# A change to a kernel

A Trainium2 kernel in raw Bass. Each change is traced through the code before it is run; then its result is given, and at the end why.

## The inputs

From the reference program:

~~~python
kernel_name = 'mk_conv_attn_hybrid_d4_conv_nhwc768_r4_341aa6'
~~~

The reference program's inputs, by name, type and shape:

~~~text
x: float32 [8, 16, 16, 192]
L0_conv_norm1_w: float32 [192]
L0_conv_norm1_b: float32 [192]
L0_conv_qkv_w: float32 [192, 576]
L0_conv_qkv_b: float32 [576]
L0_conv_proj_w: float32 [192, 192]
L0_conv_proj_b: float32 [192]
L0_conv_rel_pos_h: float32 [27, 16]
L0_conv_rel_pos_w: float32 [27, 16]
L0_conv_norm2_w: float32 [192]
L0_conv_norm2_b: float32 [192]
L0_conv_fc1_w: float32 [192, 768]
L0_conv_fc1_b: float32 [768]
L0_conv_fc2_w: float32 [768, 192]
L0_conv_fc2_b: float32 [192]
L1_conv_w1: float32 [2, 8, 24, 24]
L1_conv_w2: float32 [2, 8, 24, 24]
L1_conv_b1: float32 [2, 8, 24]
L1_conv_b2: float32 [2, 8, 24]
L2_attn_Wqkv: float32 [192, 576]
L2_attn_bqkv: float32 [576]
L2_attn_Wo: float32 [192, 192]
L2_attn_bo: float32 [192]
L2_attn_Wconv: float32 [12, 1, 33, 1]
L2_ffn_router_w: float32 [8, 192]
L2_ffn_w1: float32 [8, 512, 192]
L2_ffn_w2: float32 [8, 192, 512]
L3_attn_w_qkv: float32 [192, 576]
L3_attn_w_proj: float32 [192, 192]
L3_ffn_router_w: float32 [192, 8]
L3_ffn_w1: float32 [8, 192, 768]
L3_ffn_b1: float32 [8, 768]
L3_ffn_w2: float32 [8, 768, 192]
L3_ffn_b2: float32 [8, 192]
~~~

## The kernel

This version passes the check below. Parts that the changes do not touch are left out, as marked.

~~~python
import math
from contextlib import ExitStack, contextmanager
import concourse.bass as bass
from concourse import mybir
F32 = mybir.dt.float32
BF16 = mybir.dt.bfloat16
F16 = mybir.dt.float16
I32 = mybir.dt.int32
U32 = mybir.dt.uint32
ALU = mybir.AluOpType
ACT = mybir.ActivationFunctionType
AX = mybir.AxisListType
B, HH, WW, C = 8, 16, 16, 192
T = HH * WW
P = 128
NT = B * T // P
TI = T // P
NH, HD = 12, 16
CH = C // 2
# ... lines 20 to 35 left out
def rows(ap, offset, *dims):
    return bass.AP(tensor=ap.tensor, offset=offset, ap=[list(d) for d in dims])
# ... lines 38 to 44 left out
class Stage:
    def __init__(self, nc, name):
        self.nc, self.name, self.ctx, self.used = nc, name, ExitStack(), []
    def __enter__(self):
        self.ctx.__enter__()
        return self
    def __exit__(self, *e):
        left = self.ctx.__exit__(*e)
        numbers = sorted(self.used)
        first = 0
        for k in range(1, len(numbers) + 1):
            if k == len(numbers) or numbers[k] != numbers[k - 1] + 1:
                self.nc.gpsimd.sem_clear(range(numbers[first], numbers[k - 1] + 1))
                first = k
        return left
    def sb(self, name, shape, dt=F32):
        return self.ctx.enter_context(self.nc.sbuf_tensor(f"{self.name}_{name}", shape, dt))
    def ps(self, name, shape=(P, 512), dt=F32):
        return self.ctx.enter_context(self.nc.psum_tensor(f"{self.name}_{name}", list(shape), dt))
    def sem(self, name):
        sem = self.ctx.enter_context(self.nc.semaphore(f"{self.name}_{name}"))
        self.used.append(sem.num)
        return sem
    def sems(self, names):
        return [self.sem(n) for n in names.split()]
    def block(self):
        return self.ctx.enter_context(self.nc.Block())
def carve(buf, **shapes):
    tiles, at = {}, 0
# ... lines 74 to 76 left out
        tiles[name] = buf[0:prt, at:at + n].rearrange(f"p ({' '.join(names)}) -> p {' '.join(names)}", **dict(zip(names, dims)))
# ... lines 78 to 80 left out
    def __init__(self, st, transfers):
        self.transfers = transfers
        self.early_in, = st.sems("early_in")
    def start(self, sp):
        for dst, src in self.transfers:
# ... lines 86 to 89 left out
    def __init__(self, st, G, eps):
        self.nc, self.G, self.eps = st.nc, G, eps
        self.part = st.sb("stat_part", [P, 2, TI, 6])
        self.ve = st.sb("stat_ve", [P, 2, TI])
        self.exponent = st.sb("stat_exponent", [P, TI])
        self.parts_done, self.mv_done, self.pow_done, self.kept = st.sems("stat_parts stat_mv stat_pow stat_kept")
# ... lines 96 to 111 left out
        nc.gpsimd.tensor_tensor(self.G["RSTD"][:, TI * i:TI * (i + 1)], self.ve[:, u, :], self.exponent[:, :], ALU.pow).then_inc(self.kept, 1)
class Normed:
    def __init__(self, st, G, weights=None):
        self.st, self.G, self.weights = st, G, weights
        self.xn = st.sb("xn", [P, 2, TI, C])
        self.both = st.sb("xT", [CH, 2, 2 * T])
        self.xT = [self.both[:, :, u * T:(u + 1) * T] for u in range(2)]
        self.psT = [st.ps(f"psT{u}") for u in range(2)]
        self.normed, self.turned, self.xT_done, self.xT_free = st.sems("xn_done xn_turned xT_done xT_free")
# ... lines 121 to 124 left out
            nc.vector.tensor_scalar(self.xn[:, u, t, :], self.G["X"][:, bass.ds(k, 1), :].rearrange("p a c -> p (a c)"),
                                    self.G["MEAN"][:, bass.ds(k, 1)], self.G["RSTD"][:, bass.ds(k, 1)],
                                    ALU.subtract, ALU.mult).then_inc(self.normed, 1)
# ... lines 128 to 130 left out
        ps = self.psT[u][0:CH, :].rearrange("p (k n) -> p k n", k=2)
        for t in range(TI):
            for k in range(2):
                mm = nc.tensor.transpose(ps[:, k, t * P:(t + 1) * P], self.xn[:, u, t, k * CH:(k + 1) * CH], self.G["ident"][:, :])
# ... lines 135 to 138 left out
        ps = self.psT[u][0:CH, :].rearrange("p (k n) -> p k n", k=2)
# ... lines 140 to 164 left out
    def __init__(self, st, G, name, prt, dims, n=2, dmas=1, rests=()):
        self.G, self.n, self.unit = G, n, 16 * dmas
        self.p = [st.sb(f"{name}_p{u}", [prt, 3, *dims], BF16) for u in range(n)]
        self.r = [*rests, *(st.sb(f"{name}_r{u}", [prt, *dims]) for u in range(len(rests), n))]
        self.p0, self.rest, self.p1, self.p2 = st.sems(f"{name}_p0 {name}_rest {name}_p1 {name}_p2")
        self.out = [st.sem(f"{name}_out{u}") for u in range(n)]
# ... lines 171 to 206 left out
def opening(nc, G, x, w, w_conv, consts):
    with Stage(nc, "l0q") as st:
        ROWS = HB * WS
# ... lines 210 to 217 left out
        stats = LnStats(st, G, 1e-6)
# ... lines 219 to 228 left out
        ps = [psE, nm.psT[0], nm.psT[1], psQ, psK]
# ... lines 230 to 359 left out
                nc.tensor.matmul(psE[:, 0:P], G["ident"][:, :], G["ident"][:, :], start=True, stop=True)
# ... lines 361 to 425 left out
        def _(dve):
# ... lines 427 to 473 left out
            for r, a, axis in rounds:
                if r >= 2:
                    dve.wait_ge(rp.rest, FOURS * (r - 1))
                for bank in (1, 3, 4):
                    dve.wait_ge(full[bank], r + 1)
                    evacuate_rel(nc.vector.tensor_copy, bank, axis).then_inc(emptied[bank], 1)
                for u in range(FOURS):
                    rp.vector(nc, dve, columns(axis, u), *piece_of(r, u))
GQ = 4
HG = NH // GQ
MROW = 3
QR = SR + MROW
# ... lines 486 to 492 stand in the diff
        ring, lead = 4, 4
# ... lines 494 to 504 left out
        OT = st.sb("OT", [CH, 2, W2])
# ... lines 506 to 518 stand in the diff
                    yield n, s
        scored = lambda n: 0 <= n + lead < 2 * NK
        exped = lambda n: 0 <= n < 2 * NK
        def max_group(n, s):
            return n // 2 + 1 if n % 2 == 0 and s == 2 and 0 <= n // 2 + 1 < NK else None
        def pair_at(n, s, n0, s0):
            return (n - n0) // 6 if s == s0 and n >= n0 and (n - n0) % 6 == 0 and (n - n0) // 6 < NP else None
# ... lines 526 to 528 left out
        def _(sp):
            def load(k):
# ... lines 531 to 533 left out
                at = (p * 3 * C + g * GQ * HD) * W2
                term_rows(sp, QS[slot], G["qd"], at, Q_TERM, stack_in[slot])
# ... lines 536 to 541 stand in the diff
            pool.wait_ge(stats.pow_done, 1)
            for k in range(ring):
# ... lines 544 to 547 left out
            def pieces(k):
                b, g = k % 2, 4 * k
                src = nmax[b][:, :, :]
                pool.wait_ge(max_done, 8 * (k + 1))
# ... lines 552 to 567 left out
        def _(pe):
# ... lines 569 to 619 left out
                    mm = nc.tensor.transpose(psO[k % 2][:, c * P:(c + 1) * P], sums[k % 2][:, c * P:(c + 1) * P], G["ident"][:, :])
                mm.then_inc(grouped, 1)
            def turn_out(p):
# ... lines 623 to 626 left out
                for a, ps in enumerate((psA, psB)):
                    for c in range(4):
                        mm = nc.tensor.transpose(ps[0:CH, c * P:(c + 1) * P], O[p % 2][:, c, a * CH:(a + 1) * CH], G["ident"][:, :])
                    mm.then_inc(o_turned, 1)
            def project(p):
                pe.wait_ge(ot_done, 2 * (p + 1))
                for c in range(4):
                    ps = (psA, psB)[c // 2]
                    for a in range(2):
# ... lines 636 to 641 stand in the diff
            for n, s in steps():
                if scored(n):
# ... lines 644 to 650 left out
                if (k := max_group(n, s)) is not None:
                    turn_max(k)
                if (k := group_from(n, s, 3, 3)) is not None:
                    turn_group(k)
                if (p := pair_at(n, s, 9, 0)) is not None:
# ... lines 656 to 661 stand in the diff
            def exps(n, s):
                item = GQ * n + s
# ... lines 664 to 666 left out
                nc.scalar.activation(PT[n % 3][:, s, :], psST[item % 2][:, :], ACT.Exp).then_inc(exp_done, 1)
# ... lines 668 to 680 left out
            def evacuate_out(p):
                for a, ps in enumerate((psA, psB)):
# ... lines 683 to 685 left out
                    nc.scalar.activation(OT[:, a, :], ps[0:CH, :], ACT.Copy).then_inc(ot_done, 1)
            for n, s in steps():
                if exped(n):
                    exps(n, s)
                if (k := max_group(n, s)) is not None:
                    copy_max(k)
                if (k := max_group(n, s - 1)) is not None:
                    max_rows(k)
                if (k := group_from(n, s, 3, 0)) is not None:
# ... lines 695 to 700 stand in the diff
                k, u, item = n // 2, n % 2, GQ * n + s
                dve.wait_ge(s_full, item + 1)
                if u == 0 and s == 0 and k >= 2:
                    dve.wait_ge(split_done, k - 1)
                nc.vector.tensor_reduce(nmax[k % 2][:, TI * u:TI * (u + 1), s], psS[item % 2][:, :].rearrange("p (t k) -> p t k", t=TI),
                                        AX.X, ALU.max, negate=True).then_inc(max_done, 1)
            def normalise(k):
                p, g, b = k // HG, k % HG, k % 2
                dve.wait_ge(grouped, k + 1)
                if g == 0 and p >= 2:
                    dve.wait_ge(o_turned, 2 * (p - 1))
                of_heads = psO[b][:, :].rearrange("p (c h d) -> p c h d", c=4, d=32)
                nc.vector.reciprocal(inv[b][:, :, :], of_heads[:, :, :, HD]).then_inc(inverted, 1)
                dve.wait_ge(inverted, k + 1)
                nc.vector.tensor_tensor(O[p % 2][:, :, GQ * g * HD:GQ * (g + 1) * HD].rearrange("p c (h d) -> p c h d", h=GQ),
                                        of_heads[:, :, :, 0:HD], free(inv[b][:, 0, 0:1], [GQ, 4], [1, GQ], [0, HD]), ALU.mult).then_inc(norm_done, 1)
            def residual(p, a):
# ... lines 718 to 720 left out
                nc.vector.tensor_tensor(X, ps[:, 0:TI * C].rearrange("p (t c) -> p t c", t=TI), X, ALU.add).then_inc(x_added, 1)
            for n, s in steps():
                if scored(n):
                    maxima(n + lead, s)
                if (k := group_from(n, s, 4, 0)) is not None:
                    normalise(k)
                for a in range(2):
                    if (p := pair_at(n, s, 10, 1 + a)) is not None:
# ... lines 729 to 734 stand in the diff
PKP = EXT * 2
KC = 2 * T + 2 * PKP
RR = 3 * REL
RM = RR + 6
def term_rows(sp, dst, src, at, terms, sem):
    for t, piece in enumerate(terms):
        sp.dma_start(dst[t * HD:(t + 1) * HD, :, :], rows(src, at + piece * C * 2 * T, [2 * T, HD], [HD * 2 * T, GQ], [1, 2 * T])).then_inc(sem, 16)
def window_attention(nc, G, w_out, stats_eps, transfers):
    with Stage(nc, "l0a") as st:
        NP, NK = B // 2, B // 2 * HG
# ... lines 745 to 761 left out
        stats = LnStats(st, G, stats_eps)
        psS, psST, psO = [st.ps(f"psS{b}") for b in range(2)], [st.ps(f"psST{b}") for b in range(2)], [st.ps(f"psO{b}") for b in range(2)]
        psA, psB = st.ps("psA"), st.ps("psB")
        stack_in, rows_in = [st.sem(f"stack_in{k}") for k in range(ring)], [st.sem(f"rows_in{k}") for k in range(ring)]
        s_full, max_done, split, split_done, m_turned, m_copied = st.sems("s_full max_done split split_done m_turned m_copied")
        t_full, exp_done, av_done, o_copied, grouped, inverted, norm_done = st.sems("t_full exp_done av_done o_copied grouped inverted norm_done")
        o_turned, ot_done, y_full, x_added, w_in, ident_done, ones_done = st.sems("o_turned ot_done y_full x_added w_in ident_done ones_done")
# ... lines 769 to 779 left out
        def pair_at(n, s, n0, s0):
            return (n - n0) // 9 if s == s0 and n >= n0 and (n - n0) % 9 == 0 and (n - n0) // 9 < NP else None
# ... lines 782 to 784 left out
        def _(sp):
            def load(k):
# ... lines 787 to 789 left out
                at = (p * 3 * C + g * GQ * HD) * W2
# ... lines 791 to 800 left out
        def _(pool):
# ... lines 802 to 809 left out
            def pieces(k):
                b = k % 2
                src = nmax[b][:, :, :]
# ... lines 813 to 826 left out
                        nc.gpsimd.tensor_tensor(G["X"][:, :, :], G["X"][:, :, :], free(G["pb"][:, 0:1], [0, NT], [1, C]), ALU.add).then_inc(x_biased, 1)
# ... lines 828 to 917 left out
                    mm = nc.tensor.transpose(psO[k % 2][:, c * P:(c + 1) * P], sums[k % 2][:, c * P:(c + 1) * P], G["ident"][:, :])
# ... lines 919 to 926 left out
                        mm = nc.tensor.transpose(ps[0:CH, c * P:(c + 1) * P], O[p % 2][:, c, a * CH:(a + 1) * CH], G["ident"][:, :])
# ... lines 928 to 939 left out
                nc.tensor.matmul(psS[0][:, :], G["ident"][0:CH, :], G["QF"][:, 0, c * W2 % (B * T):c * W2 % (B * T) + W2], start=True, stop=True)
# ... lines 941 to 944 left out
                        nc.tensor.matmul(psB[:, 0:P], G["ident"][0:CH, :], G["QF"][:, 0, 0:P], start=True, stop=True)
# ... lines 946 to 1020 left out
            def normalise(k):
                p, g, b = k // HG, k % HG, k % 2
                dve.wait_ge(grouped, k + 1)
                if g == 0 and p >= 2:
                    dve.wait_ge(o_turned, 2 * (p - 1))
                of_heads = psO[b][:, :].rearrange("p (c h d) -> p c h d", c=4, d=32)
                nc.vector.reciprocal(inv[b][:, :, :], of_heads[:, :, :, HD]).then_inc(inverted, 1)
                dve.wait_ge(inverted, k + 1)
                nc.vector.tensor_tensor(O[p % 2][:, :, GQ * g * HD:GQ * (g + 1) * HD].rearrange("p c (h d) -> p c h d", h=GQ),
                                        of_heads[:, :, :, 0:HD], free(inv[b][:, 0, 0:1], [GQ, 4], [1, GQ], [0, HD]), ALU.mult).then_inc(norm_done, 1)
# ... lines 1031 to 1056 left out
        NP, W2 = B // 2, 2 * T
        wn, bn, W1, b1, Wd, b2 = (G["mlp"][n] for n in ("wn", "bn", "W1", "b1", "W2", "b2"))
        xn = [st.sb(f"xn{b}", [P, 4, 2 * P]) for b in range(2)]
        xT = [st.sb(f"xT{b}", [P, 2, W2]) for b in range(2)]
        hT = [st.sb(f"hT{b}", [P, MF, W2]) for b in range(2)]
        psT = [st.ps(f"psT{k}") for k in range(2)]
        psH = [st.ps(f"psH{k}") for k in range(4)]
        psY = [st.ps(f"psY{k}") for k in range(2)]
        normed, turned, xT_done, h_mm, h_done, y_full, x_added, x_biased = st.sems("normed turned xT_done h_mm h_done y_full x_added x_biased")
        xw_out, permuted, x_in = st.sems("xw_out permuted x_in")
# ... lines 1067 to 1095 left out
                        mm = nc.tensor.transpose(psT[k][:, t * P:(t + 1) * P], xn[p % 2][:, t, k * P:(k + 1) * P], G["ident"][:, :])
# ... lines 1097 to 1150 left out
                        nc.vector.tensor_scalar(xn[p % 2][:, t, dst], G["X"][:, k, src], G["MEAN"][:, k:k + 1], G["RSTD"][:, k:k + 1],
                                                ALU.subtract, ALU.mult).then_inc(normed, 1)
# ... lines 1153 to 1170 left out
def l1_afno(nc, G, w, consts, transfers):
    with Stage(nc, "l1") as st:
        NP, R = B // 2, CH + 1
# ... lines 1174 to 1180 left out
        XC, SQ, XN, XS = two("XC", [P, TI, C]), two("SQ", [P, TI, C]), two("XN", [P, TI, C]), two("XS", [P, TI, C])
# ... lines 1182 to 1185 left out
        stats = LnStats(st, G, 1e-5)
        psB = [[st.ps(f"psB{u}{a}") for a in range(2)] for u in range(2)]
        psY = [st.ps(f"psY{u}") for u in range(2)]
# ... lines 1189 to 1194 left out
        xw_out, permuted, x_in = st.sems("xw_out permuted x_in")
# ... lines 1196 to 1234 left out
                nc.gpsimd.tensor_tensor(XS[i % 2][:], G["X"][:, TI * i:TI * (i + 1), :], XN[i % 2][:], ALU.add).then_inc(xs_done, 1)
# ... lines 1236 to 1377 left out
                    V.tensor_reduce(sums[:, u, :], by_group(G["X"][:, TI * (2 * p + u), 0:1]), AX.XY, ALU.add).then_inc(sum_done, 1)
# ... lines 1379 to 1470 left out
NG = 2 * B
# ... lines 1472 to 1483 left out
        xn, xT = two("xn", [P, TI, C]), two("xT", [CH, 2, T])
# ... lines 1485 to 1489 left out
        psT = [st.ps(f"psT{u}") for u in range(2)]
        psQ, psK, psV, ps1, ps3, psC = (st.ps(n) for n in ("psQ", "psK", "psV", "ps1", "ps3", "psC"))
        normed, turned, xT_done, cleared, tp_in = st.sems("normed turned xT_done cleared tp_in")
# ... lines 1493 to 1499 left out
        ident = G["ident"]
# ... lines 1501 to 1519 left out
            def turn(i):
                u = i % 2
                pe.wait_ge(normed, TI * (i + 1))
                if i >= 2:
                    pe.wait_ge(xT_done, i - 1)
                ps = both(psT[u][0:CH, :])
                for t in range(TI):
                    for k in range(2):
                        mm = nc.tensor.transpose(ps[:, k, t * P:(t + 1) * P], xn[u][:, t, k * CH:(k + 1) * CH], ident[:, :])
                mm.then_inc(turned, 1)
# ... lines 1530 to 1546 left out
            def logits(i):
                u = i % 2
                pe.wait_ge(lm_done, 3 * (i + 1))
                if i:
                    pe.wait_ge(k1_done, i)
                for t in range(TI):
                    for a in range(2):
                        mm = nc.tensor.matmul(ps1[:, t * C + a * CH:t * C + (a + 1) * CH], QT[u][:, a, t * P:(t + 1) * P], heads(klbd[u][:, a]), start=True, stop=True)
                mm.then_inc(l1_mm, 1)
                if i:
                    pe.wait_ge(k3_done, i)
                for a in range(2):
                    mm = nc.tensor.matmul(ps3[0:CH, a * T:(a + 1) * T], heads(qlbd[u][:, a]), KT[u][:, a, :], start=True, stop=True)
                mm.then_inc(l3_mm, 1)
# ... lines 1561 to 1668 left out
                    nc.vector.tensor_scalar(xn[u][:, t, :], G["X"][:, k, :], G["MEAN"][:, k:k + 1], G["RSTD"][:, k:k + 1], ALU.subtract, ALU.mult).then_inc(normed, 1)
# ... lines 1670 to 1732 left out
def l2_inverse(nc, G, consts):
    with Stage(nc, "l2i") as st:
# ... lines 1735 to 1738 left out
        WIDE = CH + LM
        U, U2, D = (st.sb(n, [CH, NG, WIDE]) for n in ("U", "U2", "D"))
        S = st.sb("S", [CH, NG, LM])
        ps = [st.ps(f"ps{b}") for b in range(8)]
# ... lines 1743 to 1746 left out
        GB = 4
# ... lines 1748 to 1751 left out
        bank = lambda b, n: ps[b][0:CH, 0:GB * n].rearrange("p (g c) -> p g c", g=GB)
        EB, X = slice(0, CH), slice(CH, WIDE)
# ... lines 1754 to 1765 left out
                    mm = nc.tensor.transpose(ps[4 + b][0:CH, (g % GB) * CH:(g % GB + 1) * CH], K2[:, g, :], G["ident"][0:CH, 0:CH])
# ... lines 1767 to 1830 left out
                nc.vector.scalar_tensor_tensor(U[:, gs(b), EB], bank(b, CH), -1.0, free(G["ident"][0:CH, 0:1], [0, GB], [1, CH]), ALU.mult, ALU.add).then_inc(e0_done, 1)
# ... lines 1832 to 1851 left out
E = 8
FI = 512
PIECE = 2048.0
SLOT_TILES = -(-(2 * B * T + E * (P - 1)) // (2 * P)) * 2
CAP = B * T // E
def route_transfers(G, w_router, transposed, constants_too):
    t, consts = G["marks"], G["consts"]
    out = [(t["RW"][:, k, :], rows(w_router, k * CH, [1, CH], [C, E]) if transposed else w_router[k * CH:(k + 1) * CH, :]) for k in range(2)]
    if constants_too:
# ... lines 1861 to 1874 stand in the diff
            o_mm, o_done, o_ones, y_mm, x_done, settled = st.sems("o_mm o_done o_ones y_mm x_done settled")
        RW, ones, desc, tiles_at, before, steps_of = (G["marks"][n] for n in ("RW", "ones", "desc", "tiles_at", "before", "steps"))
        tri, onesb, earlier, count, token = (G[n] for n in ("tri", "onesb", "earlier", "count", "token"))
        grid = lambda name, dt=F32: st.sb(name, [P, NT, E], dt)
        Z, W, EQ, RK = grid("Z"), grid("W"), grid("EQ"), grid("RK")
# ... lines 1880 to 1883 left out
        S, SI, LO, HI = (st.sb(n, [P, top, NT], dt) for n, dt in (("S", F32), ("SI", I32), ("LO", I32), ("HI", I32)))
        tl, base, ends = (small(n, E) for n in ("tl", "base", "ends"))
        over, chosen = st.sb("over", [P, E, NT]), st.sb("chosen", [P, E, E])
        te, te_cmp = small("te", SLOT_TILES), st.sb("te_cmp", [P, SLOT_TILES, E])
        WAYS = 1 if top == 2 else 4
# ... lines 1889 to 1904 stand in the diff
        @block.sync
        def _(sp):
            extra.sync(sp)
            if top == 2:
                sp.wait_ge(kept, 16 * B)
        @block.tensor
        def _(pe):
            def turn(i):
                pe.wait_ge(normed, TI * (i + 1))
                if i >= 2:
                    pe.wait_ge(xT_done, i - 1)
                ps = psT[i % 2][0:CH, :].rearrange("p (k n) -> p k n", k=2)
                for t in range(TI):
                    for k in range(2):
                        mm = nc.tensor.transpose(ps[:, k, t * P:(t + 1) * P], XN[:, TI * i + t, k * CH:(k + 1) * CH], G["ident"][:, :])
                mm.then_inc(turned, 1)
            def logits(i):
                pe.wait_ge(xT_done, i + 1)
                for t in range(TI):
                    at = (TI * i + t) * E
                    for k in range(2):
                        mm = nc.tensor.matmul(psL[:, at:at + E], xT[i % 2][:, k, t * P:(t + 1) * P], RW[:, k, :], start=(k == 0), stop=(k == 1))
                mm.then_inc(l_mm, 1)
# ... lines 1928 to 1933 left out
            def project(i):
                pe.wait_ge(o_done, i + 1)
                if i >= D:
                    pe.wait_ge(x_done, i - D + 1)
                else:
                    pe.wait_ge(o_ones, D)
                for t in range(TI):
# ... lines 1941 to 1951 stand in the diff
                if i >= lag + 1:
                    logits(i - lag - 1)
            pe.wait_ge(picked, 1)
            nc.tensor.matmul(psU[:, 0:P], flat(MT), onesb[:, :], start=True, stop=True).then_inc(tot_mm, 1)
            nc.tensor.matmul(psP[:, 0:NT * E], tri[:, :], flat(MT), start=True, stop=False)
            pe.wait_ge(tot_done, 1)
            nc.tensor.matmul(psP[:, 0:NT * E], TT[:, :], earlier[:, 0:NT * E], start=False, stop=True)
            nc.tensor.matmul(psP[:, NT * E:NT * E + E], TT[:, :], earlier[:, NT * E:], start=True, stop=True).then_inc(pre_mm, 1)
# ... lines 1960 to 1989 left out
        else:
            @block.gpsimd
            def _(pool):
# ... lines 1993 to 2000 left out
                then(nc.gpsimd.tensor_tensor(GR[:, :], top_p[:, :], TG[:, :, 1], ALU.subtract))
                then(nc.gpsimd.tensor_scalar(GR[:, :], GR[:, :], PIECE, None, ALU.mult))
                then(nc.gpsimd.tensor_copy(TG[:, :, 2], GR[:, :]))
                then(nc.gpsimd.tensor_tensor(GR[:, :], GR[:, :], TG[:, :, 2], ALU.subtract))
# ... lines 2005 to 2011 stand in the diff
                nc.scalar.activation(xT[i % 2][:, :, :], psT[i % 2][0:CH, :].rearrange("p (k n) -> p k n", k=2), ACT.Copy).then_inc(xT_done, 1)
                act.dma_start(rows(G["xn"], i * T * row, [row, P], [P * row, TI], [1, C]), XN[:, TI * i:TI * (i + 1), :]).then_inc(kept, 16)
            act.wait_ge(shifted, 1)
            nc.scalar.activation(flat(Z), flat(Z), ACT.Exp).then_inc(exp_done, 1)
# ... lines 2016 to 2023 stand in the diff
                dve.wait_ge(o_mm, i + 1)
                if i >= D:
                    dve.wait_ge(y_mm, i - D + 1)
                nc.vector.tensor_tensor(XO[i % D][0:CH], psO[i % D][0:CH, :].rearrange("p (a n) -> p a n", a=2), G["CV"][:, :, i * T:(i + 1) * T], ALU.add).then_inc(o_done, 1)
            def residual(i):
                X = G["X"][:, TI * i:TI * (i + 1), :]
                dve.wait_ge(y_mm, i + 1)
                nc.vector.tensor_tensor(X, psY[i % D][:, 0:TI * C].rearrange("p (t c) -> p t c", t=TI), X, ALU.add).then_inc(x_done, 1)
                stats.vector(nc, dve, i, i % 2, (x_done, i + 1))
            if top == 2:
                for k in range(D):
                    nc.vector.memset(XO[k][CH:, 0, :], 1.0).then_inc(o_ones, 1)
                for i in range(B + 2):
                    if i < B:
                        with_conv(i)
                    if 1 <= i < B + 1:
# ... lines 2040 to 2049 stand in the diff
                ins.then_inc(chain, 1)
                dve.wait_ge(chain, steps[0])
# ... lines 2052 to 2055 left out
            src, src_max = logits_of, mx
            for k in range(top):
                if k:
                    link(V.scalar_tensor_tensor(RK[:], M[k - 1][:], -3e38, logits_of, ALU.mult, ALU.add))
                    link(V.tensor_reduce(best[:, :], RK[:], AX.X, ALU.max))
                    src, src_max = RK[:], best
# ... lines 2062 to 2132 left out
class ExpertWeights:
    def __init__(self, nc, G, w1t, w2t):
        self.nc, self.G, self.w1t, self.w2t = nc, G, w1t, w2t
# ... lines 2136 to 2146 left out
RING = 4
# ... lines 2148 to 2156 left out
def experts_any(nc, G, transfers, rows_out):
    with Stage(nc, "l2e") as st:
# ... lines 2159 to 2209 left out
        def _(pe):
            for sem, k in ((xt_mm, RING), (xt_done, 1), (h_mm, 4), (h_done, 4), (ht_mm, 4), (ht_done, 2), (y_mm, 2), (y_done, 2)):
                pe.sem_inc(sem, k)
            def turn_tokens(q, s):
                p = q * RING + s
                pe.wait_ge(x_in[s % RING], (q + s // RING) * 32 + 32)
                pe.wait_ge(xt_done, p + 1)
                for t in range(2):
                    nc.tensor.transpose(psX[:, t * P:(t + 1) * P], X[s % RING][:, t, 0:P], G["ident"][:, :])
                nc.tensor.transpose(psX[halves[0], 2 * P:3 * P], X[s % RING][:, 0, P:], G["ident"][:, :])
                mm = nc.tensor.matmul(psX[halves[1], 2 * P:3 * P], X[s % RING][:, 1, P:], G["ident"][:, :], start=True, stop=True)
                mm.then_inc(xt_mm, 1)
# ... lines 2222 to 2266 left out
        def _(dve):
            def turned(q, s):
# ... lines 2269 to 2318 left out
                    link(V.tensor_tensor(G["gates"][k][:, :], gk[k][:, :], den[:, :], ALU.mult))
            places()
# ... lines 2321 to 2334 stand in the diff
        self.b2 = [b[:, MF * C:] for b in self.B]
# ... lines 2336 to 2343 stand in the diff
    def load_first(self, sp, e):
# ... lines 2345 to 2351 stand in the diff
        X = [st.sb(f"X{k}", [P, TI, 2 * C]) for k in range(D)]
        XT, HT, Z, Y, R = two("XT", [P, 2, CAP]), two("HT", [P, MF, CAP]), two("Z", [P, TI, C]), two("Y", [P, TI, C]), two("R", [P, TI, C])
# ... lines 2354 to 2360 stand in the diff
        block = st.block()
        TC = CAP // P
        @block.sync
        def _(sp):
            for e in range(2, E):
# ... lines 2366 to 2368 left out
                weights.load_second(sp, e)
        @block.gpsimd
        def _(pool):
            at = lambda table, k: bass.IndirectOffsetOnAxis(ap=table[:, k:k + 1], axis=0)
            def fetch(e):
# ... lines 2374 to 2390 stand in the diff
                    fetch(e + D)
            for b in range(2):
                pool.wait_ge(r_out[b], 16 * TC * (E // 2))
        @block.tensor
        def _(pe):
            def turn(e):
                b = e % 2
                pe.wait_ge(x_in[e % D], (e // D + 1) * 16 * TC)
                if e >= 2:
                    pe.wait_ge(xt_done, e - 1)
                for t in range(TC):
                    for k, n in ((0, P), (1, HALF)):
                        mm = nc.tensor.transpose(psX[b][0:n, k * CAP + t * P:k * CAP + (t + 1) * P], X[e % D][:, t, k * P:k * P + n], G["ident"][:, :])
                mm.then_inc(xt_mm, 1)
            def hidden(e):
# ... lines 2406 to 2408 left out
                for k2 in range(H3):
                    at = H3 * e + k2
                    if at >= 2:
                        pe.wait_ge(h_done, at - 1)
                    bank = psH[at % 2]
# ... lines 2414 to 2440 left out
        def _(act):
            def hidden(e):
# ... lines 2443 to 2446 left out
                for k2 in range(H3):
                    at = H3 * e + k2
# ... lines 2449 to 2466 left out
        def _(dve):
            def copy(e):
                b = e % 2
                dve.wait_ge(xt_mm, e + 1)
                if e >= 2:
                    dve.wait_ge(h_mm, H3 * (e - 1))
                nc.vector.tensor_copy(XT[b][:, 0, :], psX[b][:, 0:CAP])
                for half in (slice(0, HALF), slice(HALF, P)):
                    cp = nc.vector.tensor_copy(XT[b][half, 1, :], psX[b][0:HALF, CAP:2 * CAP])
                cp.then_inc(xt_done, 1)
# ... lines 2477 to 2499 left out
def combined_inputs(nc, G, eps, rows_out):
    with Stage(nc, "l3p") as st:
        W, VA = G["full"]["W"], G["VA"]
        Y = [[st.sb(f"Y{i}{k}", [P, TI, C]) for k in range(2)] for i in range(B)]
        KF, QF = ([st.sb(f"{n}{u}", [CH, 2, T]) for u in range(2)] for n in ("KF", "QF"))
# ... lines 2505 to 2531 left out
            def turn(i):
                nm.tensor(nc, pe, i, i % 2)
# ... lines 2534 to 2607 left out
def constants():
# ... lines 2609 to 2618 left out
    for u in range(2):
# ... lines 2620 to 2624 left out
        for w in (1, 2, 3):
            row = 2 * (w - 1) + u
# ... lines 2627 to 2641 left out
    turned = np.roll(freq, F2, 1)
# ... lines 2643 to 2664 left out
class Network:
    def __init__(self, nc, w, consts, ctx):
        self.nc, self.w, self.consts, self.ctx, self.tail = nc, w, consts, ctx, ExitStack()
        self.G = {"consts": consts, "steady": ctx.enter_context(nc.semaphore("steady"))}
        self.sb(ctx, X=(P, NT, C), MV=(P, NT, 2), RSTD=(P, NT), ident=(P, P), early0=(P, EARLY), early1=(P, EARLY))
        for name, n, dt in (("tri", P, BF16), ("onesb", P, BF16), ("earlier", NT * E + E, BF16), ("count", P, I32), ("token", 2 * NT, F16)):
            self.G[name] = ctx.enter_context(nc.sbuf_tensor(name, [P, n], dt))
        self.G["MEAN"] = self.G["MV"][:, :, 0]
        self.dram(xw=(B * T, C), xr=(B * T, C), band=(NH, P * TW), xn=(B * T, C))
        self.dram(BF16, qd=(B, 3 * C * T), kd=(B, 3 * C * T))
    def sb(self, ctx, **shapes):
        for name, shape in shapes.items():
            self.G[name] = ctx.enter_context(self.nc.sbuf_tensor(name, list(shape), F32))
# ... lines 2678 to 2715 left out
    def two_experts(self, rows_out):
        nc, G, w = self.nc, self.G, self.part("L2_ffn_")
# ... lines 2718 to 2737 stand in the diff
        net.window_attention()
        net.window_mlp()
        net.fourier()
        net.landmark_attention()
# ... lines 2742 to 2749 stand in the diff
    from concourse.bass_utils import run_bass_kernel_spmd
    nc = bacc.Bacc("TRN2", target_bir_lowering=False, num_devices=1)
    arrays = {}
    def dram_input(name, a):
        arrays[name] = np.ascontiguousarray(a)
        return nc.dram_tensor(name, arrays[name].shape, mybir.dt.from_np(arrays[name].dtype), kind="ExternalInput").ap()
# ... lines 2756 to 2759 left out
    w1, b1, w2, b2 = (np.asarray(inputs[f"L3_ffn_{n}"]) for n in ("w1", "b1", "w2", "b2"))
    w["w13"] = dram_input("in_w13", np.concatenate([w1[:, :P], np.tile(w1[:, P:], (1, 2, 1)), b1.reshape(E, MF, P).transpose(0, 2, 1)], 2))
    w["w23"] = dram_input("in_w23", np.concatenate([w2.reshape(E, MF, P, C).transpose(0, 2, 1, 3).reshape(E, P, MF * C), np.tile(b2.reshape(E, 1, C), (1, P, 1))], 2))
# ... lines 2763 to 2766 left out
~~~

## The check

Each version is built for the chip and then run in the instruction-level simulator with its race detector on. The run must end, and the outputs must be finite and agree with the reference within bounds. A version can fail by a data race, a semaphore race, a deadlock, NaN or inf, wrong values, a read of memory that it has not written, or a refusal by the build. The simulator fills memory that was never written with NaN and refuses most reads of bytes that still belong to an earlier tile. The race detector takes semaphore waits and drains, with what follows from them, as order. Queue order serves between TensorE's matmuls and transposes, except in the row-tile case below; on another engine it does not order a compute instruction's write after an earlier compute instruction's read, whatever the distance. It also counts as data races, when nothing orders them, two engines on one PSUM bank and 32-partition quadrant, reads included; two matmuls from different row tiles of one tiling mode into one bank and quadrant; and two Pool instructions in which different Q7 cores both read or both write the same 16 partitions, the cores being counted from each operand's start partition. A wait on an engine's compute instruction covers its earlier compute instructions. Most reads of SBUF or PSUM bytes last written under another tensor's name are refused, padding included.

## Change 1, to the kernel above

~~~diff
--- before.py
+++ after.py
@@ -486,7 +486,46 @@
 def full_tiles(G, buf, w_qkv, w_out):
     t = G["full"] = carve(buf, W=(CH, 2, 3 * C), Wo=(CH, 2, C))
     return [(t["W"], w_qkv.rearrange("(k p) n -> p k n", p=CH)), (t["Wo"], w_out.rearrange("(a p) n -> p a n", p=CH))]
-def full_attention(nc, G, stats_eps):
+class LastRouterFront:
+    def __init__(self, st, G, out):
+        self.G, self.out = G, out
+        self.XN = st.sb("XN", [P, NT, C])
+        self.xT = [st.sb(f"xT{u}", [CH, 2, T]) for u in range(2)]
+        self.psL = st.ps("psL")
+        self.normed, self.turned, self.xT_done, self.l_mm = st.sems("normed turned xT_done l_mm")
+        self.x_kept, self.x_out, self.xn_kept = st.sems("x_kept x_out xn_kept")
+    def normalise(self, nc, i):
+        G = self.G
+        for k in range(TI * i, TI * (i + 1)):
+            nc.vector.tensor_scalar(self.XN[:, k, :], G["X"][:, k, :], G["MEAN"][:, k:k + 1], G["RSTD"][:, k:k + 1], ALU.subtract, ALU.mult).then_inc(self.normed, 1)
+    def turn(self, nc, pe, i, bank):
+        pe.wait_ge(self.normed, TI * (i + 1))
+        ps = bank[0:CH, :].rearrange("p (k n) -> p k n", k=2)
+        for t in range(TI):
+            for k in range(2):
+                mm = nc.tensor.transpose(ps[:, k, t * P:(t + 1) * P], self.XN[:, TI * i + t, k * CH:(k + 1) * CH], self.G["ident"][:, :])
+        mm.then_inc(self.turned, 1)
+    def copy(self, eng, copy, i, bank):
+        eng.wait_ge(self.turned, i + 1)
+        if i >= 2:
+            eng.wait_ge(self.l_mm, i - 1)
+        copy(self.xT[i % 2][:, :, :], bank[0:CH, :].rearrange("p (k n) -> p k n", k=2)).then_inc(self.xT_done, 1)
+    def logits(self, nc, pe, i):
+        pe.wait_ge(self.xT_done, i + 1)
+        for t in range(TI):
+            at = (TI * i + t) * E
+            for k in range(2):
+                mm = nc.tensor.matmul(self.psL[:, at:at + E], self.xT[i % 2][:, k, t * P:(t + 1) * P], self.G["marks"]["RW"][:, k, :], start=(k == 0), stop=(k == 1))
+        mm.then_inc(self.l_mm, 1)
+    def keep(self, sp, p, x_added):
+        tiles, row0 = slice(4 * p, 4 * (p + 1)), 4 * p * P
+        sp.wait_ge(x_added, 2 * (p + 1))
+        X, xn = self.G["X"][:, tiles, :], self.G["xn3"]
+        sp.dma_start(rows(xn, row0 * 2 * C + C, [2 * C, P], [P * 2 * C, 4], [1, C]), X).then_inc(self.x_kept, 16)
+        sp.dma_start(rows(self.out, row0 * C, [C, P], [P * C, 4], [1, C]), X).then_inc(self.x_out, 16)
+        sp.wait_ge(self.normed, 4 * (p + 1))
+        sp.dma_start(rows(xn, row0 * 2 * C, [2 * C, P], [P * 2 * C, 4], [1, C]), self.XN[:, tiles, :]).then_inc(self.xn_kept, 16)
+def full_attention(nc, G, stats_eps, router):
     with Stage(nc, "l3a") as st:
         NP, NK = B // 2, B // 2 * HG
         W2 = 2 * T
@@ -506,13 +545,15 @@
         Wo = G["full"]["Wo"]
         V = G["VA"]
         stats = LnStats(st, G, stats_eps)
-        psS, psST, psO = [st.ps(f"psS{b}") for b in range(2)], [st.ps(f"psST{b}") for b in range(2)], [st.ps(f"psO{b}") for b in range(2)]
+        psS, psST, psO = [st.ps("psS0"), router.psL], [st.ps(f"psST{b}") for b in range(2)], [st.ps(f"psO{b}") for b in range(2)]
         psA, psB = st.ps("psA"), st.ps("psB")
         stack_in, rows_in = [st.sem(f"stack_in{k}") for k in range(ring)], [st.sem(f"rows_in{k}") for k in range(ring)]
         s_full, max_done, split, split_done, m_turned, m_copied = st.sems("s_full max_done split split_done m_turned m_copied")
         t_full, exp_done, av_done, o_copied, grouped, inverted, norm_done = st.sems("t_full exp_done av_done o_copied grouped inverted norm_done")
         o_turned, ot_done, y_full, x_added, ident_done, ones_done = st.sems("o_turned ot_done y_full x_added ident_done ones_done")
         block = st.block()
+        TURNS = ((20, 1, 0), (21, 1, 1), (22, 1, 2), (24, 3, 3), (25, 3, 4), (27, 0, 5))
+        COPIES = {(20, 2): 0, (21, 2): 1, (22, 3): 2, (25, 0): 3, (26, 1): 4, (27, 1): 5}
         def steps():
             for n in range(-lead, 2 * NK + 6):
                 for s in range(GQ):
@@ -536,6 +577,8 @@
                 term_rows(sp, KS[slot], G["kd"], at, K_TERM, stack_in[slot])
             for k in range(NK):
                 load(k)
+            for p in range(NP):
+                router.keep(sp, p, x_added)
         @block.gpsimd
         def _(pool):
             stats.init(pool)
@@ -636,6 +679,13 @@
                         mm = nc.tensor.matmul(ps[:, c % 2 * C:(c % 2 + 1) * C], OT[:, a, c * P:(c + 1) * P], Wo[:, a, :], start=(a == 0), stop=(a == 1))
                     if c % 2:
                         mm.then_inc(y_full, 1)
+            def turn_tokens(k):
+                i = TURNS[k][2]
+                if i:
+                    router.logits(nc, pe, i - 1)
+                else:
+                    pe.wait_ge(max_done, 2 * GQ * NK)
+                router.turn(nc, pe, i, psS[0])
             pe.wait_ge(ident_done, 1)
             for c in range(8):
                 nc.tensor.matmul(psS[0][:, 0:NH * 32], G["ident"][:, :], V[:, c, :, :].rearrange("p h d -> p (h d)"), start=True, stop=True)
@@ -656,6 +706,15 @@
                     turn_out(p)
                 if (p := pair_at(n, s, 10, 0)) is not None:
                     project(p)
+                    if p == NP - 1:
+                        router.logits(nc, pe, TURNS[-1][2])
+                for k, at in enumerate(TURNS):
+                    if at[:2] == (n, s):
+                        turn_tokens(k)
+            for i in range(B - 2, B):
+                router.turn(nc, pe, i, psST[i % 2])
+            for i in range(B - 2, B):
+                router.logits(nc, pe, i)
         @block.scalar
         def _(act):
             nc.scalar.activation(identb[:, :], G["ident"][:, :], ACT.Copy).then_inc(ident_done, 1)
@@ -695,6 +754,8 @@
                     copy_out(k)
                 if (p := pair_at(n, s, 9, 1)) is not None:
                     evacuate_out(p)
+            for i in range(B - 2, B):
+                router.copy(act, lambda dst, src: nc.scalar.activation(dst, src, ACT.Copy), i, psST[i % 2])
         @block.vector
         def _(dve):
             def maxima(n, s):
@@ -729,6 +790,14 @@
                         residual(p, a)
                     if (p := pair_at(n, s, 11, 1 + 2 * a)) is not None:
                         stats.vector(nc, dve, 2 * p + a, a, (x_added, 2 * p + a + 1))
+                    if (p := pair_at(n, s, 12, 2 * a)) is not None and p < NP - 1:
+                        dve.wait_ge(stats.kept, 2 * p + a + 3)
+                        router.normalise(nc, 2 * p + a)
+                if (n, s) in COPIES:
+                    router.copy(dve, nc.vector.tensor_copy, COPIES[n, s], psS[0])
+            for i in range(B - 2, B):
+                dve.wait_ge(stats.kept, i + 3)
+                router.normalise(nc, i)
 A0 = (0, T + EXT)
 EX = slice(W0, T + EXT)
 PK = 96
@@ -1861,14 +1930,14 @@
         out += [(t[name], consts[name]) for name in ("ones", "desc", "tiles_at", "before", "steps")]
         out += [(G[name][:, :], consts[name]) for name in ("tri", "onesb", "earlier", "count", "token")]
     return out
-def route(nc, G, name, top, side):
+def route(nc, G, name, top, side, front=None):
     with Stage(nc, name) as st:
         TILES = SLOT_TILES if top == 2 else B * T // P
-        row = C if top == 2 else 2 * C
-        XN = st.sb("XN", [P, NT, C])
-        xT = [st.sb(f"xT{u}", [CH, 2, T]) for u in range(2)]
+        row = C
         D = 2
         if top == 2:
+            XN = st.sb("XN", [P, NT, C])
+            xT = [st.sb(f"xT{u}", [CH, 2, T]) for u in range(2)]
             Wo = G["marks"]["Wo"]
             XO = [st.sb(f"XO{k}", [CH + 1, 2, T]) for k in range(D)]
             stats = LnStats(st, G, 1e-5)
@@ -1889,16 +1958,17 @@
         OH, OHT = st.sb("OH", [P, top * NT, TILES], F16), st.sb("OHT", [P, top * NT, WAYS * TILES], F16)
         TG, GR = st.sb("TG", [P, NT, 4], F16), small("GR")
         OL = [st.sb(f"OL{k}", [P, NT, P], F16) for k in range(top)]
-        psT = [st.ps(f"psT{u}") for u in range(2)]
-        psL, psI, psU, psP, psTab = (st.ps(n) for n in ("psL", "psI", "psU", "psP", "psTab"))
-        psO, psY = [psU, psP], [psTab, st.ps("psY1")]
+        psI, psU, psP, psTab = (st.ps(n) for n in ("psI", "psU", "psP", "psTab"))
+        if top == 2:
+            psT, psL = [st.ps(f"psT{u}") for u in range(2)], st.ps("psL")
+            psO, psY = [psU, psP], [psTab, st.ps("psY1")]
+        else:
+            psL = front.psL
         normed, turned, xT_done, l_mm, kept = st.sems("normed turned xT_done l_mm kept")
         exp_done, probs, imp_mm, tot_mm, tot_done, pre_mm, hot_done, low_done, tab_mm, chain, slots_done = st.sems(
             "exp_done probs imp_mm tot_mm tot_done pre_mm hot_done low_done tab_mm chain slots_done")
         picked, shifted, top_done, pool_chain, pieces_done, tiles_done, base_done = st.sems("picked shifted top_done pool_chain pieces_done tiles_done base_done")
         extra = side(st)
-        if top == 1:
-            kept = extra.xn_kept
         block = st.block()
         flat = lambda g: g[:].rearrange("p t e -> p (t e)")
         logits_of = psL[:, 0:NT * E].rearrange("p (t e) -> p t e", t=NT)
@@ -1941,11 +2011,11 @@
                     for a, n in ((0, CH + 1), (1, CH)):
                         mm = nc.tensor.matmul(psY[i % D][:, t * C:(t + 1) * C], XO[i % D][0:n, a, t * P:(t + 1) * P], Wo[0:n, a, :], start=(a == 0), stop=(a == 1))
                 mm.then_inc(y_mm, 1)
-            lag = 3 if top == 2 else 0
-            for i in range(B + lag + 1):
-                if top == 2 and i < B:
+            lag = 3
+            for i in range(B + lag + 1 if top == 2 else 0):
+                if i < B:
                     heads_out(i)
-                if top == 2 and 1 <= i < B + 1:
+                if 1 <= i < B + 1:
                     project(i - 1)
                 if lag <= i < B + lag:
                     turn(i - lag)
@@ -2005,7 +2075,7 @@
                 nc.gpsimd.tensor_scalar(TG[:, :, 3], GR[:, :], PIECE, None, ALU.mult).then_inc(pieces_done, 1)
         @block.scalar
         def _(act):
-            for i in range(B):
+            for i in range(B if top == 2 else 0):
                 act.wait_ge(turned, i + 1)
                 if i >= 2:
                     act.wait_ge(l_mm, i - 1)
@@ -2016,8 +2086,7 @@
         @block.vector
         def _(dve):
             def normalise(i):
-                if top == 2:
-                    dve.wait_ge(stats.kept, i + 3)
+                dve.wait_ge(stats.kept, i + 3)
                 for k in range(TI * i, TI * (i + 1)):
                     nc.vector.tensor_scalar(XN[:, k, :], G["X"][:, k, :], G["MEAN"][:, k:k + 1], G["RSTD"][:, k:k + 1], ALU.subtract, ALU.mult).then_inc(normed, 1)
             def with_conv(i):
@@ -2040,10 +2109,7 @@
                         residual(i - 1)
                     if i >= 2:
                         normalise(i - 2)
-            else:
-                for i in range(B):
-                    normalise(i)
-            dve.wait_ge(l_mm, B)
+            dve.wait_ge(*((l_mm, B) if top == 2 else (front.l_mm, B)))
             steps = [0]
             def link(ins):
                 steps[0] += 1
@@ -2321,14 +2387,13 @@
             slots_of_pairs(dve, slot)
             gates()
 class AllExperts:
-    def __init__(self, nc, ctx, G, w1, w2, out):
-        self.G, self.w1, self.w2, self.out = G, w1, w2, out
+    def __init__(self, nc, ctx, w1, w2):
+        self.w1, self.w2 = w1, w2
         self.st = ctx.enter_context(Stage(nc, "l3w"))
         self.A = [self.st.sb(f"A{e}", [P, 2 * FF + MF]) for e in range(E)]
         self.B = [self.st.sb(f"B{e}", [P, MF * C + C]) for e in range(E)]
         self.a_in = [self.st.sem(f"a_in{e}") for e in range(E)]
         self.b_in = [self.st.sem(f"b_in{e}") for e in range(E)]
-        self.x_kept, self.x_out, self.xn_kept = self.st.sems("x_kept x_out xn_kept")
         self.W1 = [a[:, 0:2 * FF].rearrange("p (k m) -> p k m", k=2) for a in self.A]
         self.b1 = [a[:, 2 * FF:] for a in self.A]
         self.W2 = [b[:, 0:MF * C].rearrange("p (m c) -> p m c", m=MF) for b in self.B]
@@ -2336,8 +2401,6 @@
     def __call__(self, st):
         return self
     def sync(self, sp):
-        sp.dma_start(rows(self.G["xn"], C, [2 * C, P], [P * 2 * C, NT], [1, C]), self.G["X"][:, :, :]).then_inc(self.x_kept, 16)
-        sp.dma_start(rows(self.out, 0, [C, P], [P * C, NT], [1, C]), self.G["X"][:, :, :]).then_inc(self.x_out, 16)
         for e in range(2):
             self.load_first(sp, e)
             self.load_second(sp, e)
@@ -2345,7 +2408,7 @@
         sp.dma_start(self.A[e][:, :], self.w1[e]).then_inc(self.a_in[e], 16)
     def load_second(self, sp, e):
         sp.dma_start(self.B[e][:, :], self.w2[e]).then_inc(self.b_in[e], 16)
-def experts_each(nc, G, weights, out):
+def experts_each(nc, G, weights, out, front):
     with Stage(nc, "l3e") as st:
         two = lambda name, shape: [st.sb(f"{name}{b}", shape) for b in range(2)]
         D = 4
@@ -2354,7 +2417,7 @@
         gate, table = G["gate_at"], st.sb("table", [P, 1])
         W1, b1, W2, b2 = weights.W1, weights.b1, weights.W2, weights.b2
         psX, psY = [st.ps(f"psX{b}") for b in range(2)], [st.ps(f"psY{t}") for t in range(CAP // P)]
-        psH = [[st.ps(f"psH{k}{h}") for h in range(2)] for k in range(2)]
+        psH = [[st.ps(f"psH{k}{h}") if (k, h) != (1, 1) else front.psL for h in range(2)] for k in range(2)]
         x_in, r_out = [st.sem(f"x_in{k}") for k in range(D)], st.sems("r_out0 r_out1")
         xt_mm, xt_done, h_mm, h_done, y_mm, z_done, y_done, r_done = st.sems("xt_mm xt_done h_mm h_done y_mm z_done y_done r_done")
         H3 = MF // 2
@@ -2374,17 +2437,17 @@
                 if e >= D:
                     pool.wait_ge(r_done, TC * (e - D + 1))
                 for t in range(TC):
-                    pool.indirect_dma_start(out=X[e % D][:, t, :], out_offset=None, in_=G["xn"], in_offset=at(G["token_at"], TC * e + t)).then_inc(x_in[e % D], 16)
+                    pool.indirect_dma_start(out=X[e % D][:, t, :], out_offset=None, in_=G["xn3"], in_offset=at(G["token_at"], TC * e + t)).then_inc(x_in[e % D], 16)
             def put(e):
                 for t in range(TC):
                     pool.wait_ge(r_done, TC * e + t + 1)
                     pool.indirect_dma_start(out=out, out_offset=at(G["result_at"], TC * e + t), in_=R[e % 2][:, t, :], in_offset=None,
                                             bounds_check=B * T - 1, oob_is_err=False).then_inc(r_out[e % 2], 16)
-            pool.wait_ge(weights.x_kept, 16)
-            pool.wait_ge(weights.xn_kept, 16 * B)
+            pool.wait_ge(front.x_kept, 16 * (B // 2))
+            pool.wait_ge(front.xn_kept, 16 * (B // 2))
             for e in range(D):
                 fetch(e)
-            pool.wait_ge(weights.x_out, 16)
+            pool.wait_ge(front.x_out, 16 * (B // 2))
             for e in range(E):
                 put(e)
                 if e + D < E:
@@ -2718,20 +2781,19 @@
         G["ys"] = nc.dram_tensor("ys2", [2 * B * T, C], F32).ap()
         with self.tail:
             experts_any(nc, G, route_transfers(G, self.w["L3_ffn_router_w"], False, False), rows_out)
-    def full_attention(self, rows_out):
+    def full_attention(self, rows_out, front):
         with ExitStack() as ctx:
             G = dict(self.G, VA=ctx.enter_context(self.nc.sbuf_tensor("Vall3", [P, NT, NH, 32], F32)))
             combined_inputs(self.nc, G, 1e-5, rows_out)
-            full_attention(self.nc, G, 1e-5)
-    def one_expert(self, out):
+            full_attention(self.nc, G, 1e-5, front)
+    def one_expert(self, out, front):
         nc, G = self.nc, self.G
-        G["xn"] = nc.dram_tensor("xn3", [B * T, 2 * C], F32).ap()
         with ExitStack() as ctx:
             G["gate_at"] = ctx.enter_context(nc.sbuf_tensor("gate_at", [P, B * T // P], F32))
             G["result_at"] = ctx.enter_context(nc.sbuf_tensor("result_at", [P, B * T // P], U32))
-            weights = AllExperts(nc, ctx, G, self.w["w13"], self.w["w23"], out)
-            route(nc, G, "l3r", 1, weights)
-            experts_each(nc, G, weights, out)
+            weights = AllExperts(nc, ctx, self.w["w13"], self.w["w23"])
+            route(nc, G, "l3r", 1, weights, front)
+            experts_each(nc, G, weights, out, front)
 def build(nc, w, consts, out):
     with ExitStack() as ctx:
         net = Network(nc, w, consts, ctx)
@@ -2742,8 +2804,11 @@
         with Stage(nc, "l2y") as between:
             rows_out = [between.sem(f"rows_out{r}") for r in range(RING)]
             net.two_experts(rows_out)
-            net.full_attention(rows_out)
-        net.one_expert(out.rearrange("b h w c -> (b h w) c"))
+            with Stage(nc, "l3f") as across:
+                net.G["xn3"], flat_out = nc.dram_tensor("xn3", [B * T, 2 * C], F32).ap(), out.rearrange("b h w c -> (b h w) c")
+                front = LastRouterFront(across, net.G, flat_out)
+                net.full_attention(rows_out, front)
+                net.one_expert(flat_out, front)
 def kernel(**inputs):
     import concourse.bacc as bacc
     import numpy as np
~~~

### Trace

1. Hunks in order.
 - New `LastRouterFront`: `XN` [128,16,192], `xT0/1` [96,2,256], bank `psL`, seven semaphores.
 - `full_attention`: `psS[1]` becomes `router.psL`; adds the `TURNS` and `COPIES` tables.
 - SP: four `keep` calls. PE: `turn_tokens`, `logits(5)` after the last project, and a tail for images 6 and 7. ACT: tail copies. DVE: normalise calls, six copies, and a tail.
 - `route`: XN, xT, psT, psY only for top 2; top 1 uses `front.psL` and waits `front.l_mm`.
 - `AllExperts` loses G, out and three semaphores; `experts_each` takes `front.psL` as `psH[1][1]` and gathers from `xn3`.
 - `Network` and `build`: stage `l3f` surrounds the last two phases.

2. Constants: B=8, TI=2, NP=4, HG=3, NK=12, GQ=4, lead=4. `steps()` gives n=-4..29, s=0..3. `scored(n)` needs n+4<24, so the last score is at (19,3), item 95. `max_done` ends at 96 and `2 * GQ * NK` is 96, so the count agrees.

3. Can a turn overwrite a score bank still read by DVE? Image 0's turn at (20,1) does `pe.wait_ge(max_done, 2 * GQ * NK)`. All maxima on psS0 and psL are then complete. The first logits into psL are `logits(0)` at (21,1), later on PE, so the same wait covers them. DVE issues its last maximum at (19,3), before any new copy, so that wait is no cycle on the DVE side.

4. PE and DVE trips on psS0.
 - Image 0: turn (20,1), copy (20,2).
 - Image 1: at (21,1) `logits(0)` waits xT_done≥1, then turns; copy (21,2).
 - Image 2: turn (22,1) after xT_done≥2; copy (22,3) waits l_mm≥1, issued at (21,1).
 - Image 3: turn (24,3) after xT_done≥3; copy (25,0) waits l_mm≥2, issued at (22,1).
 - Image 4: turn (25,3) after xT_done≥4; copy (26,1) waits l_mm≥3, issued at (24,3).
 - Image 5: turn (27,0) after xT_done≥5; copy (27,1) waits l_mm≥4, issued at (25,3).
 Every turn follows the previous copy of the same bank, because `router.logits(nc, pe, i - 1)` comes first. Every copy into `xT[i % 2]` follows logits of i-2. No bank collision and no xT overwrite.

5. Are the normed rows there? Normalise runs at n=12, 18, 24 with s=0 and 2 for images 0..5. The turn of 3 at (24,3) needs normed≥8, made at (18,2). The turn of 4 at (25,3) needs 10, made at (24,0). The turn of 5 at (27,0) needs 12, made at (24,2). None points forward.

6. Tail. `logits(5)` at (28,0) needs xT_done≥6, made by DVE at (27,1). PE then turns 6 into psST0 at normed≥14 and 7 into psST1 at normed≥16. DVE reaches these after residuals at (28,1),(28,2) and stats at (29,1),(29,3); kept≥9 and ≥10 follow. ACT copies 6 with l_mm≥5 and 7 with l_mm≥6, both already issued by PE.
 Can xT_done be met by different increments? ACT's copy 6 waits turned≥7, and PE issues that turn after its wait on xT_done≥6, so DVE's six increments precede ACT's. `logits(6)` and `logits(7)` wait 7 and 8, which ACT posts in order. Closed.
 psST's last reader is ACT's Exp. The PE products consuming PT need those exps; their wait is among left-out lines, and nothing printed contradicts it.

7. Do the kept waits close a cycle? `dve.wait_ge(stats.kept, 2 * p + a + 3)` has the offset of `route`'s `i + 3`. At (12,0) DVE has finished maxima through n'=15 (`pieces(7)`) plus the maxima for (16,0). At (18,0) it has finished through n'=21, which is `pieces(10)`. If Pool served statistics 0 only after `pieces(8)`, there would be a cycle. Pool's loop over pieces and statistics is left out. Statistics 0 and 1 are issued at (11,1) and (11,3), the same step at which `pieces(7)` becomes possible; 2 and 3 come at n=17, with `pieces(10)`. Serving them there fits both waits. This remains open, with no printed fault.

8. Data of normalise: MEAN is written by DVE and RSTD by Pool. The Trainium skill's Vector engine page warns that a DVE write read by the next DVE instruction as a scalar can be stale without a semaphore. Here the wait on `kept` follows Pool's power, which follows the statistics, so MEAN and RSTD have landed.

9. `keep(p)`: waits x_added≥2(p+1), copies four tiles of X to columns C..2C of xn3 and to out, then waits normed≥4(p+1) and copies XN to columns 0..C. Row start 4p·128, steps 2C, 128·2C and 1: shape [128,4,192] on both sides. X is not rewritten after its residual, and XN is written once.
 Four DMAs share each semaphore. The Trainium skill's DMA page warns about intermediate counts on shared semaphores, but Pool waits `16 * (B // 2)`=64, the full total, before gathers and before `put`. The DMAs may outlive the l3a stage; their semaphores and `XN` belong to l3f, which stays open, and `X` to `Network`, which stays open too.

10. PSUM. `full_attention`: psS0, psL, two psST, two psO, psA, psB = 8. `route` top 1: psL, psI, psU, psP, psTab = 5. `experts_each`: two psX, two psY, three psH, psL = 8. `combined_inputs` now runs with seven banks; printed members show two through `nm`, while its other declarations are left out. psL keeps one tensor name throughout, and route reads its 128 columns, all written by logits 0..7. Each start flag clears bits only, and every two-matmul group finishes before the next, so earlier columns stay.

11. RW is loaded by `experts_any`'s transfers before `full_attention` and formerly survived that phase to reach `route`, so reading it sooner meets written bytes.
 SBUF: l3f holds 12288+4096=16384 bytes per partition through attention and experts. The total cannot be formed, since EARLY and many buffers are left out.

12. Removed blocks. In `route` top 1, printed uses of XN, xT, psT, kept and stats lie in top-2 branches or in functions called only there. `pe` runs zero loop trips, ACT likewise, and DVE waits front.l_mm≥8, already reached. `AllExperts` no longer uses G or out in its methods. On exit of l3f its semaphores have complete counts, and the DMA ones were waited in full.

13. Weighing: the riskiest new access is the reuse of psS0 and psL for tokens and logits; `pe.wait_ge(max_done, 2 * GQ * NK)` and the `logits(i - 1)` before each turn close it. Remaining doubts are Pool's place for the statistics (a hang) and the bank count of `combined_inputs` (a refusal), both unprinted. The forecast is a pass.

Verdict before the run: it passes the check (chance of passing: 68 in 100).

### Result

The version passed the check. It also gave the right result on a Trainium2 chip.

## Why change 1 passed

A near version was refused by the build:

~~~text
AssertionError: ran out of PSUM while allocating tensor l3e_psH11 (dt.float32[128, 512])
  line 2811, in build: net.one_expert(flat_out, front)
  line 2796, in one_expert: experts_each(nc, G, weights, out, front)
  line 2420, in experts_each: psH = [[st.ps(f"psH{k}{h}") for h in range(2)] for k in range(2)]
  line 63, in ps: return self.ctx.enter_context(self.nc.psum_tensor(f"{self.name}_{name}", list(shape), dt))
~~~

From that version to this one:

~~~diff
--- before.py
+++ after.py
@@ -2418,5 +2418,5 @@
         W1, b1, W2, b2 = weights.W1, weights.b1, weights.W2, weights.b2
         psX, psY = [st.ps(f"psX{b}") for b in range(2)], [st.ps(f"psY{t}") for t in range(CAP // P)]
-        psH = [[st.ps(f"psH{k}{h}") for h in range(2)] for k in range(2)]
+        psH = [[st.ps(f"psH{k}{h}") if (k, h) != (1, 1) else front.psL for h in range(2)] for k in range(2)]
         x_in, r_out = [st.sem(f"x_in{k}") for k in range(D)], st.sems("r_out0 r_out1")
         xt_mm, xt_done, h_mm, h_done, y_mm, z_done, y_done, r_done = st.sems("xt_mm xt_done h_mm h_done y_mm z_done y_done r_done")
~~~

The tightest place is the PSUM budget. `self.psL = st.ps("psL")` belongs to the stage `l3f`, opened around both `net.full_attention(rows_out, front)` and `net.one_expert(flat_out, front)`, so it is held in every stage inside. The PSUM skill page gives 8 banks of 2 KiB per partition; a [128, 512] fp32 tensor fills one.

`experts_each` wants two `psX`, two `psY` (`CAP // P` = 2) and four `psH`: eight already. With `psL` held that makes nine. The near version opened all four `psH`, and its message names `l3e_psH11`, the ninth. The line `if (k, h) != (1, 1) else front.psL` makes the held bank serve as the fourth, so the count is eight. `[st.ps("psS0"), router.psL]` does the same for attention: psS0, psL, two `psST`, two `psO`, `psA`, `psB`.

Sharing is safe in attention because `pe.wait_ge(max_done, 2 * GQ * NK)` holds the first turn, and so `logits(0)`, behind all 96 maxima. In `route`, `psL = front.psL` is read before the experts' stage: `route`'s `block` has ended before that stage issues its matmuls, and the run supports that order.

The trace in hindsight. The forecast was right. Step 10 decided it: eight banks in attention, five in `route`, eight in `experts_each`, all recounted alike; the near version's message confirms its last sum. Step 13 ranked the `psS0` and `psL` handover first; steps 3 and 4 close it, with the counts 96 and the `l_mm` waits 1 to 4 recounted.

Step 7 (Pool's statistics), step 6 (`psST` readers), step 10 (`combined_inputs` banks) and step 11 (space total) rested on left-out lines; the passing run settles all of them for this version. Step 10 did not ask what orders `route`'s reads of `psL` before the experts' matmuls.

To carry over. When a change keeps a PSUM bank allocated across several stages, recount the eight banks in every stage inside its lifetime. Where a stage reuses the held bank, find the wait, or the end of a `block`, that covers its last reader.
